# A change to a kernel

A Trainium2 kernel in raw Bass for eight cores. Each change is traced through the code before it is run; then its result is given, and at the end why.

## The inputs

From the reference program:

~~~python
kernel_name = 'mk_recurrent_d1_jaxref_1024_cb2ffc'
def setup_inputs(seed: int = 0):
    np.random.seed(seed)
    _w = jnp.asarray
    def _L0_attn_setup():
        import jax, jax.numpy as jnp
        import numpy as np
        HEAD_DIM = 128
        HIDDEN_DIM = 1024
        B, S = (4, 4096)
        key = jax.random.key(seed)
        k_x, k_q, k_k, k_v, k_o = jax.random.split(key, 5)
        scale = 1.0 / np.sqrt(HIDDEN_DIM)
        return {'x': jax.random.normal(k_x, (B, S, HIDDEN_DIM), dtype=jnp.float32), 'head_dim_mask': jnp.ones((HEAD_DIM,), dtype=jnp.int32), 'w_q': jax.random.normal(k_q, (HIDDEN_DIM, HEAD_DIM), dtype=jnp.float32) * scale, 'w_k': jax.random.normal(k_k, (HIDDEN_DIM, HEAD_DIM), dtype=jnp.float32) * scale, 'w_v': jax.random.normal(k_v, (HIDDEN_DIM, HEAD_DIM), dtype=jnp.float32) * scale, 'w_o': jax.random.normal(k_o, (HEAD_DIM, HIDDEN_DIM), dtype=jnp.float32) * (1.0 / np.sqrt(HEAD_DIM))}
    _L0_attn_in = _L0_attn_setup()
    def _L0_ffn_setup():
        import jax, jax.numpy as jnp
        import numpy as np
        INT4_QMAX = 7.0
        def simulate_quantize_int4(w):
            scale = jnp.max(jnp.abs(w)) / INT4_QMAX
            q = jnp.clip(jnp.round(w / scale), -8.0, 7.0)
            return q * scale
        key = jax.random.key(seed)
        k_x, k_w, k_bias, k_a, k_b = jax.random.split(key, 5)
        d_in, features, rank = (1024, 1024, 16)
        x = jax.random.normal(k_x, (4, 8192, d_in), dtype=jnp.float32)
        kernel = jax.random.normal(k_w, (d_in, features), dtype=jnp.float32)
        bias = jax.random.normal(k_bias, (features,), dtype=jnp.float32)
        a = jax.random.normal(k_a, (d_in, rank), dtype=jnp.float32) * (1.0 / np.sqrt(d_in))
        b = jax.random.normal(k_b, (rank, features), dtype=jnp.float32) * 0.01
        return {'x': x, 'kernel': kernel, 'bias': bias, 'a': a, 'b': b}
    _L0_ffn_in = _L0_ffn_setup()
    _d = {
        "L0_attn_x": _L0_attn_in["x"],
        "L0_attn_head_dim_mask": _L0_attn_in["head_dim_mask"],
        "L0_attn_w_q": _L0_attn_in["w_q"],
        "L0_attn_w_k": _L0_attn_in["w_k"],
        "L0_attn_w_v": _L0_attn_in["w_v"],
        "L0_attn_w_o": _L0_attn_in["w_o"],
        "L0_ffn_kernel": _L0_ffn_in["kernel"],
        "L0_ffn_bias": _L0_ffn_in["bias"],
        "L0_ffn_a": _L0_ffn_in["a"],
        "L0_ffn_b": _L0_ffn_in["b"],
    }
    _x0 = _d["L0_attn_x"]
    _d["L0_attn_x"] = jax.random.normal(jax.random.fold_in(jax.random.key(seed), 1), (16, 2048, 1024), dtype=_x0.dtype)
    del _x0
    return _d
~~~

## The kernel

This version passes the check below. Parts that the changes do not touch are left out, as marked.

~~~python
import contextlib
import numpy as np
import concourse.bass as bass
import concourse.mybir as mybir
from concourse.bass_utils import run_bass_kernel_spmd
F32 = mybir.dt.float32
BF16 = mybir.dt.bfloat16
I32 = mybir.dt.int32
Alu = mybir.AluOpType
Act = mybir.ActivationFunctionType
AX = mybir.AxisListType
NCORES = 8
SEQ_PER_CORE = 2
S = 2048
D = 1024
NTB = S // 128
NG = S // 512
NKC = D // 128
VA = 144
C_ATT = float(np.float32(1.0) / np.sqrt(np.float32(128.0)))
LN_EPS = 1e-5
ROUND = 12582912.0
def build_nc():
    nc = bass.Bass("TRN2", target_bir_lowering=False)
    x_hbm = nc.dram_tensor("x", [SEQ_PER_CORE * S, D], F32, kind="ExternalInput")
    mask_hbm = nc.dram_tensor("mask", [128, 1], I32, kind="ExternalInput")
    wq_hbm = nc.dram_tensor("wq", [D, 128], F32, kind="ExternalInput")
    wk_hbm = nc.dram_tensor("wk", [D, 128], F32, kind="ExternalInput")
    wv_hbm = nc.dram_tensor("wv", [D, 128], F32, kind="ExternalInput")
    wo_hbm = nc.dram_tensor("wo", [128, D], F32, kind="ExternalInput")
    kern_hbm = nc.dram_tensor("kern", [D, D], F32, kind="ExternalInput")
    bias_hbm = nc.dram_tensor("fbias", [1, D], F32, kind="ExternalInput")
    a_hbm = nc.dram_tensor("la", [D, 16], F32, kind="ExternalInput")
    b_hbm = nc.dram_tensor("lb", [16, D], F32, kind="ExternalInput")
    y_hbm = nc.dram_tensor("y", [SEQ_PER_CORE * S, D], F32, kind="ExternalOutput")
    ctx = contextlib.ExitStack()
    def sb(name, shape, dtype):
        return ctx.enter_context(nc.sbuf_tensor(name, shape, dtype))
    def sem(name):
        return ctx.enter_context(nc.semaphore(name))
    identf = sb("identf", [128, 128], F32)
# ... lines 42 to 45 left out
    wo_h = sb("wo_h", [128, D], BF16); wo_l = sb("wo_l", [128, D], BF16)
# ... lines 47 to 67 left out
    xTh = sb("xTh", [128, NKC * S], BF16); xTl = sb("xTl", [128, NKC * S], BF16)
    Qh = sb("Qh", [128, S], BF16); Ql = sb("Ql", [128, S], BF16)
    Kh = sb("Kh", [128, S], BF16); Kl = sb("Kl", [128, S], BF16)
    Vh = sb("Vh", [128, S], BF16); Vl = sb("Vl", [128, S], BF16)
    xat = [sb(f"xat{i}", [128, 512], BF16) for i in range(2)]
    xstk = sb("xstk", [128, S], BF16)
    hTh = sb("hTh", [128, 256], BF16); hTl = sb("hTl", [128, 256], BF16)
    G = [sb(f"G{i}", [128, D], F32) for i in range(2)]
    tanh_sb = sb("tanh_sb", [128, D], F32)
    xio = [sb(f"xio{i}", [128, D], F32) for i in range(2)]
    arena = sb("arena", [128, NKC * D], F32)
    A_sb = [arena[:, i * S:(i + 1) * S] for i in range(2)]
    arena_at = nc.lookup_mloc(arena).addr
    ATh = nc.alloc_sbuf_tensor_at("ATh", [128, 16 * 256], BF16, offset=arena_at + 16384)
    ATl = nc.alloc_sbuf_tensor_at("ATl", [128, 16 * 256], BF16, offset=arena_at + 24576)
    wst = G
    a_st = nc.alloc_sbuf_tensor_at("a_st", [128, 128], F32, offset=nc.lookup_mloc(xio[0]).addr)
    iof = nc.alloc_sbuf_tensor_at("iof", [128, 128], I32, offset=nc.lookup_mloc(xio[0]).addr + 512)
    iop = nc.alloc_sbuf_tensor_at("iop", [128, 128], I32, offset=nc.lookup_mloc(xio[0]).addr + 1024)
    krow = nc.alloc_sbuf_tensor_at("krow", [1, 128], F32, offset=nc.lookup_mloc(xio[0]).addr + 1536)
    onesr = nc.alloc_sbuf_tensor_at("onesr", [1, 128], F32, offset=nc.lookup_mloc(xio[0]).addr + 2048)
    b_st = tanh_sb
    PS = ctx.enter_context(nc.psum_tensor("PS", [128, 2048], F32))
    W = [ctx.enter_context(nc.psum_tensor(f"W{i}", [128, 512], F32)) for i in range(4)]
    ld_x = [sem(f"ld_x{i}") for i in range(4)]
    ld_res = [sem(f"ld_res{i}") for i in range(2)]
    st_y = [sem(f"st_y{i}") for i in range(2)]
    ld_w = [sem(f"ld_w{i}") for i in range(2)]
    ld_wv, ld_wo = sem("ld_wv"), sem("ld_wo")
    ld_k = [sem(f"ld_k{i}") for i in range(4)]
    ld_a, ld_mask, ld_b = sem("ld_a"), sem("ld_mask"), sem("ld_b")
    p_tx = sem("p_tx")
    p_q, p_k, p_va, p_xt = sem("p_q"), sem("p_k"), sem("p_va"), sem("p_xt")
    p_kt, p_kb = sem("p_kt"), sem("p_kb")
    p_s = sem("p_s")
    p_ta = sem("p_ta")
    p_f = sem("p_f")
    p_av, p_wo = sem("p_av"), sem("p_wo")
    v_id, v_ones, v_eps, v_mask, v_wom = (
        sem("v_id"), sem("v_ones"), sem("v_eps"), sem("v_mask"), sem("v_wom"))
    v_amax, v_kmax, v_krow, v_kM, v_krec, v_inv, v_sc, v_is = (
        sem("v_amax"), sem("v_kmax"), sem("v_krow"), sem("v_kM"), sem("v_krec"), sem("v_inv"),
        sem("v_sc"), sem("v_is"))
    v_kr, v_kq, v_bh, v_bst = sem("v_kr"), sem("v_kq"), sem("v_bh"), sem("v_bst")
    v_bn, v_mv, v_xn, v_xl = sem("v_bn"), sem("v_mv"), sem("v_xn"), sem("v_xl")
    v_ql, v_kl, v_vl, v_xal, v_xt = (
        sem("v_ql"), sem("v_kl"), sem("v_vl"), sem("v_xal"), sem("v_xt"))
    v_mx, v_nm, v_al, v_as, v_rc, v_rs = (
        sem("v_mx"), sem("v_nm"), sem("v_al"), sem("v_as"), sem("v_rc"), sem("v_rs"))
    v_g, v_hl, v_w = sem("v_g"), sem("v_hl"), sem("v_w")
    a_ln, a_rstd, a_xh = sem("a_ln"), sem("a_rstd"), sem("a_xh")
    a_qh, a_kh, a_vh, a_xah = sem("a_qh"), sem("a_kh"), sem("a_vh"), sem("a_xah")
    a_exp, a_ah, a_th, a_hh = sem("a_exp"), sem("a_ah"), sem("a_th"), sem("a_hh")
    g_iota, g_set, g_whi, g_wlo, g_ahi, g_alo, g_out = (
        sem("g_iota"), sem("g_set"), sem("g_whi"), sem("g_wlo"), sem("g_ahi"), sem("g_alo"),
        sem("g_out"))
    def xT_of(t, b):
        q = b % NTB
        return t.rearrange("p (c t) -> p c t", t=S)[:, :, q * 128:(q + 1) * 128]
    def xT_chunk(t, c, b):
        q = b % NTB
        return t[:, c * S + q * 128:c * S + (q + 1) * 128]
    def chunks(t):
        return t.rearrange("p (c t) -> p c t", t=128)
    def va_of(psum):
        return psum[:, 0:2 * VA].rearrange("p (i n) -> p i n", i=2)
    def AT_of(t, b, h):
        i = b % 2
        return t.rearrange("p (k q) -> p k q", q=256)[:, 8 * h:8 * h + 8, i * 128:(i + 1) * 128]
    def sync_program(e):
        def x_load(b):
            if b >= 4:
                e.wait_ge(v_xn, b - 3)
            e.dma_start(xin[b % 4][:, :], x_hbm[b * 128:(b + 1) * 128, :]).then_inc(ld_x[b % 4], 16)
        def res_load(b):
            if b == 0:
                e.wait_ge(g_alo, 1)
                e.wait_ge(v_id, 2)
                e.wait_ge(v_kM, 1)
                e.wait_ge(p_kb, 1)
            if b >= 2:
                e.wait_ge(st_y[b % 2], 16 * (b // 2))
            e.dma_start(xio[b % 2][:, :], x_hbm[b * 128:(b + 1) * 128, :]).then_inc(ld_res[b % 2], 16)
        for b in range(NTB):
            x_load(b)
        for s in range(SEQ_PER_CORE):
            b0 = s * NTB
            if s == 0:
                for b in range(NTB, NTB + 4):
                    x_load(b)
            else:
                for b in range(b0 + 4, b0 + NTB):
                    x_load(b)
            res_load(b0)
            res_load(b0 + 1)
            for b in range(b0, b0 + NTB):
                e.wait_ge(g_out, b + 1)
                e.dma_start(y_hbm[b * 128:(b + 1) * 128, :], xio[b % 2][:, :]).then_inc(st_y[b % 2], 16)
                if b + 2 < b0 + NTB:
                    res_load(b + 2)
        for i in range(2):
            e.wait_ge(st_y[i], 16 * NTB)
    def tensor_program(e):
        def x_transposes(b):
            e.wait_ge(v_xn, b + 1)
            h = b % 2
            if b == NTB or b == NTB + 1:
                e.wait_ge(v_al, 2 * (NTB - 1) + h + 1)
            elif b >= 2:
                e.wait_ge(v_xl, b - 1)
            for c in range(NKC):
                mm = e.matmul(PS[:, h * 1024 + c * 128:h * 1024 + (c + 1) * 128],
                              xn[h][:, c * 128:(c + 1) * 128], identf[:, :],
                              start=c % 4 == 0, stop=c % 4 == 3, is_transpose=True)
            mm.then_inc(p_tx, 1)
        def proj(g, w_h, w_l, ps, done):
            gc = (g % NG) * 512
            for c in range(NKC):
                e.matmul(ps[:, :], w_h[:, c * 128:(c + 1) * 128],
                         xTh[:, c * S + gc:c * S + gc + 512], start=c == 0, stop=False)
                e.matmul(ps[:, :], w_l[:, c * 128:(c + 1) * 128],
                         xTh[:, c * S + gc:c * S + gc + 512], start=False, stop=False)
                mm = e.matmul(ps[:, :], w_h[:, c * 128:(c + 1) * 128],
                              xTl[:, c * S + gc:c * S + gc + 512], start=False, stop=c == NKC - 1)
            mm.then_inc(done, 1)
        def v_and_xa(g, i):
            ps = W[2 + i]
            for j in range(2):
                b = g * 4 + 2 * i + j
                out = ps[:, j * VA:(j + 1) * VA]
                for c in range(NKC):
                    hi, lo = va_h[:, c * VA:(c + 1) * VA], va_l[:, c * VA:(c + 1) * VA]
                    e.matmul(out, xT_chunk(xTh, c, b), hi, start=c == 0, stop=False)
                    e.matmul(out, xT_chunk(xTh, c, b), lo, start=False, stop=False)
                    mm = e.matmul(out, xT_chunk(xTl, c, b), hi, start=False, stop=c == NKC - 1)
            mm.then_inc(p_va, 1)
        def xa_transposes(g):
            e.wait_ge(v_xal, 2 * g + 2)
            e.wait_ge(v_kl, g + 1)
            if g == 0:
                e.wait_ge(g_set, 7)
            ps = W[1][:, 0:256].bitcast(BF16)
            for i in range(4):
                mm = e.matmul(ps[:, i * 128:(i + 1) * 128], xat[g % 2][:, i * 128:(i + 1) * 128],
                              identb[:, :], start=True, stop=True, is_transpose=True)
            mm.then_inc(p_xt, 1)
        def scores(b):
            q = b % NTB
            qs = slice(q * 128, (q + 1) * 128)
            for j in range(4):
                ks = slice(j * 512, (j + 1) * 512)
                if q == 0:
                    if j == 0:
                        e.wait_ge(v_ql, (b // NTB + 1) * NG)
                        e.wait_ge(v_kl, (b // NTB + 1) * NG)
                    e.wait_ge(v_xl, b + 15 + j // 2)
                else:
                    e.wait_ge(v_al, 2 * (b - 1) + j // 2 + 1)
                e.matmul(PS[:, ks], Qh[:, qs], Kh[:, ks], start=True, stop=False)
                e.matmul(PS[:, ks], Qh[:, qs], Kl[:, ks], start=False, stop=False)
                mm = e.matmul(PS[:, ks], Ql[:, qs], Kh[:, ks], start=False, stop=True)
                if j % 2 == 1:
                    mm.then_inc(p_s, 1)
        def ffn(b, h):
            q = b % NTB
            if b == 0 and h == 0:
                e.wait_ge(v_kq, NKC)
                e.wait_ge(v_bst, 1)
            if q == 0 and h == 0:
                e.wait_ge(v_xt, (b // NTB + 1) * NG)
            if q > 0:
                e.wait_ge(v_g, 2 * (b - 1) + h + 1)
            ps = W[h][:, :]
            for c in range(NKC):
                mv_ = q_sb[:, c * D + h * 512:c * D + (h + 1) * 512]
                e.matmul(ps, xT_chunk(xTh, c, b), mv_, start=c == 0, stop=False)
                e.matmul(ps, xT_chunk(xTl, c, b), mv_, start=False, stop=False)
            e.matmul(ps, xstk[:, q * 128:(q + 1) * 128], bst[:, h * 512:(h + 1) * 512],
                     start=False, stop=True).then_inc(p_f, 1)
        def a_transposes(b):
            for h in range(2):
                e.wait_ge(a_exp, 2 * b + h + 1)
                for k in range(8 * h, 8 * h + 8):
                    mm = e.matmul(PS[:, k * 128:(k + 1) * 128],
                                  A_sb[b % 2][:, k * 128:(k + 1) * 128], identf[:, :],
                                  start=k % 4 == 0, stop=k % 4 == 3, is_transpose=True)
                mm.then_inc(p_ta, 1)
        def av(p):
            e.wait_ge(v_al, 4 * p + 4)
            if p % 8 == 0:
                e.wait_ge(v_vl, (p // 8 + 1) * 8)
                e.wait_ge(v_xal, (p // 8 + 1) * 8)
            else:
                e.wait_ge(v_w, 4 * p)
            out = W[3][:, 0:256]
            for k in range(16):
                vs, at = slice(k * 128, (k + 1) * 128), slice(k * 256, (k + 1) * 256)
                e.matmul(out, Vh[:, vs], ATh[:, at], start=k == 0, stop=False)
                e.matmul(out, Vl[:, vs], ATh[:, at], start=False, stop=False)
                mm = e.matmul(out, Vh[:, vs], ATl[:, at], start=False, stop=k == 15)
            mm.then_inc(p_av, 1)
        def wo(b):
            i = slice((b % 2) * 128, (b % 2 + 1) * 128)
            for h in range(2):
                hs = slice(h * 512, (h + 1) * 512)
                if h == 0:
                    e.wait_ge(v_hl, b // 2 + 1)
                    if b == 0:
                        e.wait_ge(g_wlo, 4)
                    if b % NTB > 0:
                        e.wait_ge(v_w, 2 * (b - 1) + 1)
                elif b % 2 == 1:
                    e.wait_ge(v_w, 2 * b)
                ps = W[2 + h][:, :]
                e.matmul(ps, hTh[:, i], wo_h[:, hs], start=True, stop=False)
                e.matmul(ps, hTh[:, i], wo_l[:, hs], start=False, stop=False)
                e.matmul(ps, hTl[:, i], wo_h[:, hs], start=False, stop=True).then_inc(p_wo, 1)
        e.wait_ge(v_id, 2)
        for b in range(4):
            x_transposes(b)
        for s in range(SEQ_PER_CORE):
            for it in range(NG):
                g = s * NG + it
# ... lines 291 to 293 left out
                if g == 0:
                    e.wait_ge(g_wlo, 1)
                elif it > 0:
                    e.wait_ge(v_ql, g)
                else:
# ... lines 299 to 307 left out
                elif it > 0:
                    e.wait_ge(v_vl, 2 * g - 1)
                    e.wait_ge(v_xal, 2 * g - 1)
                else:
                    e.wait_ge(v_w, 2 * (s * NTB - 1) + 1)
                v_and_xa(g, 0)
                if nb:
                    x_transposes(nb + 1)
                if s == 0 and it == 1:
                    e.wait_ge(v_kmax, 1)
                    e.wait_ge(v_xt, 1)
                    e.matmul(W[1][0:1, 0:128], kmaxc[:, :], identf[:, :], start=True, stop=True,
                             is_transpose=True).then_inc(p_kt, 1)
                if s == 0 and it == 2:
                    e.wait_ge(v_sc, 1)
                    e.wait_ge(v_ones, 1)
                    e.wait_ge(v_xt, 2)
                    e.matmul(W[1][:, 0:3], onesr[0:1, :], ksc[0:1, 0:3], start=True,
                             stop=True).then_inc(p_kb, 1)
                if it > 0:
                    e.wait_ge(v_vl, 2 * g)
                    e.wait_ge(v_xal, 2 * g)
                elif s > 0:
                    e.wait_ge(v_w, 2 * s * NTB)
                v_and_xa(g, 1)
                if nb:
# ... lines 334 to 338 left out
                else:
                    e.wait_ge(v_xt, g)
                if s == 0 and it == 1:
                    e.wait_ge(v_krow, 1)
                if s == 0 and it == 2:
                    e.wait_ge(v_is, 1)
                proj(g, wk_h, wk_l, W[1], p_k)
                if nb:
                    x_transposes(nb + 3)
            xa_transposes(s * NG + NG - 1)
            b0 = s * NTB
            for b in range(b0, b0 + NTB):
                scores(b)
                if b >= b0 + 2:
                    wo(b - 2)
                ffn(b, 0)
                a_transposes(b)
                ffn(b, 1)
                if b % 2 == 1:
                    av(b // 2)
            if s == 0:
                x_transposes(NTB)
                x_transposes(NTB + 1)
            wo(b0 + NTB - 2)
            wo(b0 + NTB - 1)
            if s == 0:
                x_transposes(NTB + 2)
                x_transposes(NTB + 3)
    def vector_program(e):
        def stats(b):
            e.wait_ge(ld_x[b % 4], 16 * (b // 4 + 1))
            r = b % 8 * 12
            if b >= 8:
                e.wait_ge(v_mv, b - 7)
            for h in range(2):
                e.bn_stats(bnst[:, r + h * 6:r + (h + 1) * 6],
                           xin[b % 4][:, h * 512:(h + 1) * 512]).then_inc(v_bn, 1)
            e.wait_ge(v_bn, 2 * b + 2)
            e.bn_aggr(mv[:, 2 * b:2 * b + 2], bnst[:, r:r + 12]).then_inc(v_mv, 1)
        def normalize(b):
            e.wait_ge(a_rstd, b // 4 + 1)
            if b >= 2:
                e.wait_ge(p_tx, b - 1)
            e.tensor_scalar(xn[b % 2][:, :], xin[b % 4][:, :], mv[:, 2 * b:2 * b + 1],
                            rstd[:, b:b + 1], Alu.subtract, Alu.mult).then_inc(v_xn, 1)
        def x_low(b):
            h = b % 2
            e.wait_ge(a_xh, b + 1)
            e.tensor_tensor(xT_of(xTl, b), chunks(PS[:, h * 1024:(h + 1) * 1024]), xT_of(xTh, b),
                            Alu.subtract).then_inc(v_xl, 1)
        def va_low(g, i):
            n = 2 * g + i + 1
# ... lines 391 to 394 left out
            e.tensor_tensor(Vl[:, tb * 128:(tb + 2) * 128].rearrange("p (i n) -> p i n", i=2),
                            src[:, :, 0:128],
                            Vh[:, tb * 128:(tb + 2) * 128].rearrange("p (i n) -> p i n", i=2),
                            Alu.subtract).then_inc(v_vl, 1)
            xv = xat[g % 2][:, i * 256:(i + 1) * 256].rearrange("p (i n) -> p i n", i=2)
            e.tensor_tensor(xv[:, :, 16:32], src[:, :, 128:144], xv[:, :, 0:16],
                            Alu.subtract).then_inc(v_xal, 1)
        def xa_copy(g):
            gc = (g % NG) * 512
            e.wait_ge(p_xt, g + 1)
            e.tensor_copy(xstk[:, gc:gc + 512], W[1][:, 0:256].bitcast(BF16)).then_inc(v_xt, 1)
        def kernel_max(i):
            e.wait_ge(ld_k[i], 16)
            e.tensor_reduce(km[:, 2 * i:2 * i + 2],
                            arena[:, i * 2048:(i + 1) * 2048].rearrange("p (c n) -> p c n", c=2),
                            AX.X, Alu.max, apply_absolute_value=True).then_inc(v_amax, 1)
        def kernel_chunk(c):
            ch = arena[:, c * D:(c + 1) * D]
            e.tensor_scalar(ch, ch, invsc[:, 0:1], ROUND, Alu.mult, Alu.add).then_inc(v_kr, 1)
            e.wait_ge(v_kr, c + 1)
            e.tensor_scalar(q_sb[:, c * D:(c + 1) * D], ch, ROUND, None,
                            Alu.subtract).then_inc(v_kq, 1)
        def stacked_b():
            e.wait_ge(ld_b, 16 * 5)
            e.tensor_scalar(bst[:, :], b_st[:, :], invsc[:, 0:1], None, Alu.mult).then_inc(v_bh, 1)
            e.wait_ge(v_bh, 1)
            e.scalar_tensor_tensor(bst[32:64, :], b_st[32:64, :], invsc[32:64, 0:1], bst[32:64, :],
                                   Alu.mult, Alu.subtract)
            e.scalar_tensor_tensor(bst[96:128, :], b_st[96:128, :], invsc[96:128, 0:1],
                                   bst[96:128, :], Alu.mult, Alu.subtract).then_inc(v_bst, 1)
        def w_half(b, h):
            e.wait_ge(p_wo, 2 * b + h + 1)
            hs = slice(h * 512, (h + 1) * 512)
            if h == 0:
                e.wait_ge(v_rs, b + 1)
                e.wait_ge(v_g, 2 * b + 2)
            e.scalar_tensor_tensor(G[b % 2][:, hs], W[2 + h][:, :], rs[:, b:b + 1],
                                   G[b % 2][:, hs], Alu.mult, Alu.mult).then_inc(v_w, 1)
        def gate(b, h):
            hs = slice(h * 512, (h + 1) * 512)
            e.wait_ge(a_th, 2 * b + h + 1)
            if h == 0 and b >= 2:
                e.wait_ge(g_out, b - 1)
            if b < 2 and h == 0:
                e.wait_ge(g_wlo, 4)
            e.scalar_tensor_tensor(G[b % 2][:, hs], tanh_sb[:, hs], 1.0, W[h][:, :], Alu.add,
                                   Alu.mult).then_inc(v_g, 1)
        def h_low(p):
            e.wait_ge(a_hh, p + 1)
            e.tensor_tensor(hTl[:, :], W[3][:, 0:256], hTh[:, :], Alu.subtract).then_inc(v_hl, 1)
        e.wait_ge(g_iota, 1)
        e.tensor_tensor(identf[:, :], iof[:, :], iop[:, :], Alu.is_equal).then_inc(v_id, 1)
        e.tensor_tensor(identb[:, :], iof[:, :], iop[:, :], Alu.is_equal).then_inc(v_id, 1)
        e.memset(onesr[:, :], 1.0).then_inc(v_ones, 1)
        e.memset(epsb[:, :], LN_EPS).then_inc(v_eps, 1)
        for b in range(4):
# ... lines 451 to 455 left out
        for s in range(SEQ_PER_CORE):
            b0 = s * NTB
            x_low(b0)
            normalize(b0 + 2)
            x_low(b0 + 1)
            normalize(b0 + 3)
            x_low(b0 + 2)
# ... lines 463 to 470 left out
            for it in range(NG):
# ... lines 472 to 478 left out
                e.scalar_tensor_tensor(Ql[:, qcols], W[0][:, :], C_ATT, Qh[:, qcols], Alu.mult,
                                       Alu.subtract).then_inc(v_ql, 1)
                if nb:
                    x_low(nb)
# ... lines 483 to 516 left out
                e.tensor_tensor(Kl[:, qcols], W[1][:, :], Kh[:, qcols],
                                Alu.subtract).then_inc(v_kl, 1)
                if nb:
                    x_low(nb + 3)
# ... lines 521 to 523 left out
                if s == 0 and it == 2:
                    e.wait_ge(v_is, 1)
                    stacked_b()
                    for c in range(4):
                        kernel_chunk(c)
                if s == 0 and it == 3:
                    for c in range(4, 8):
                        kernel_chunk(c)
            xa_copy(s * NG + NG - 1)
            for b in range(b0, b0 + NTB):
                i = b % 2
                for h in range(2):
                    e.wait_ge(p_s, 2 * b + h + 1)
                    e.tensor_reduce(nm2[:, 2 * i + h:2 * i + h + 1], PS[:, h * 1024:(h + 1) * 1024],
                                    AX.X, Alu.max).then_inc(v_mx, 1)
                e.wait_ge(v_mx, 2 * b + 2)
                e.tensor_reduce(nmax[:, i:i + 1], nm2[:, 2 * i:2 * i + 2], AX.X, Alu.max,
                                negate=True).then_inc(v_nm, 1)
                if b >= b0 + 2:
                    w_half(b - 2, 0)
                    w_half(b - 2, 1)
                gate(b, 0)
                for h in range(2):
                    e.wait_ge(a_ah, 2 * b + h + 1)
                    e.tensor_tensor(AT_of(ATl, b, h), chunks(PS[:, h * 1024:(h + 1) * 1024]),
                                    AT_of(ATh, b, h), Alu.subtract).then_inc(v_al, 1)
                e.tensor_tensor(asum[:, i:i + 1], asum2[:, 2 * i:2 * i + 1],
                                asum2[:, 2 * i + 1:2 * i + 2], Alu.add).then_inc(v_as, 1)
                e.wait_ge(v_as, b + 1)
                e.reciprocal(arec[:, i:i + 1], asum[:, i:i + 1]).then_inc(v_rc, 1)
                e.wait_ge(v_rc, b + 1)
                e.tensor_scalar(rs[:, b:b + 1], arec[:, i:i + 1], invsc[:, 2:3], None,
                                Alu.mult).then_inc(v_rs, 1)
                gate(b, 1)
                if i == 1:
                    h_low(b // 2)
                if s == 0 and b == NTB - 3:
                    for n in range(NTB, NTB + 4):
                        stats(n)
            if s == 0:
                normalize(NTB)
                normalize(NTB + 1)
            for b in (b0 + NTB - 2, b0 + NTB - 1):
                w_half(b, 0)
                w_half(b, 1)
    def scalar_program(e):
        def inv_std(g):
            e.wait_ge(v_mv, 4 * g + 4)
            if g == 0:
                e.wait_ge(v_eps, 1)
            if g > 0:
                e.wait_ge(a_rstd, g)
            var = mv[:, 8 * g:8 * g + 8].rearrange("p (b n) -> p b n", n=2)[:, :, 1]
            e.activation(lnv[:, :], var, Act.Ln, bias=epsb[:, 0:1], scale=1.0).then_inc(a_ln, 1)
            e.wait_ge(a_ln, g + 1)
            e.activation(rstd[:, 4 * g:4 * g + 4], lnv[:, :], Act.Exp, bias=0.0,
                         scale=-0.5).then_inc(a_rstd, 1)
        def x_high(b):
            h = b % 2
            e.wait_ge(p_tx, b + 1)
            e.copy(xT_of(xTh, b), chunks(PS[:, h * 1024:(h + 1) * 1024])).then_inc(a_xh, 1)
        def va_high(g, i):
            tb = (g % NG) * 4 + 2 * i
            src = va_of(W[2 + i])
            e.wait_ge(p_va, 2 * g + i + 1)
            e.copy(Vh[:, tb * 128:(tb + 2) * 128].rearrange("p (i n) -> p i n", i=2),
                   src[:, :, 0:128]).then_inc(a_vh, 1)
            if g >= 2:
                e.wait_ge(p_xt, g - 1)
            elif g == 0 and i == 0:
                e.wait_ge(g_set, 3)
            xv = xat[g % 2][:, i * 256:(i + 1) * 256].rearrange("p (i n) -> p i n", i=2)
            e.copy(xv[:, :, 0:16], src[:, :, 128:144])
            e.copy(xv[:, :, 32:48], src[:, :, 128:144]).then_inc(a_xah, 1)
        e.dma_start(wst[0].rearrange("p (c n) -> p c n", c=NKC),
                    wq_hbm.rearrange("(c p) n -> p c n", p=128)).then_inc(ld_w[0], 16)
# ... lines 600 to 605 left out
        for s in range(SEQ_PER_CORE):
# ... lines 607 to 610 left out
            for it in range(NG):
# ... lines 612 to 625 left out
                e.wait_ge(p_k, g + 1)
                e.copy(Kh[:, qcols], W[1][:, :]).then_inc(a_kh, 1)
                if nb:
                    x_high(nb + 3)
                if it + 2 < NG:
                    inv_std(g + 2)
            for b in range(b0, b0 + NTB):
                i = b % 2
                for h in range(2):
                    if h == 0:
                        e.wait_ge(v_nm, b + 1)
                        if b == 0:
                            e.wait_ge(v_kq, NKC)
                        if b >= 2:
                            e.wait_ge(p_ta, 2 * b - 2)
                            e.wait_ge(v_as, b - 1)
                    e.activation(A_sb[i][:, h * 1024:(h + 1) * 1024],
                                 PS[:, h * 1024:(h + 1) * 1024], Act.Exp, bias=nmax[:, i:i + 1],
                                 scale=1.0,
                                 accum_out=asum2[:, 2 * i + h:2 * i + h + 1]).then_inc(a_exp, 1)
                def gate_tanh(h):
                    hs = slice(h * 512, (h + 1) * 512)
                    e.wait_ge(p_f, 2 * b + h + 1)
                    if b == 0:
                        e.wait_ge(v_bst, 1)
                    else:
                        e.wait_ge(v_g, 2 * b + h - 1)
                    e.activation(tanh_sb[:, hs], W[h][:, :], Act.Tanh, bias=0.0,
                                 scale=invsc[:, 2:3]).then_inc(a_th, 1)
                gate_tanh(0)
                for h in range(2):
                    e.wait_ge(p_ta, 2 * b + h + 1)
                    if i == 0 and h == 0 and b >= 2:
                        e.wait_ge(p_av, b // 2)
                    e.copy(AT_of(ATh, b, h),
                           chunks(PS[:, h * 1024:(h + 1) * 1024])).then_inc(a_ah, 1)
                gate_tanh(1)
                if i == 1:
                    e.wait_ge(p_av, b // 2 + 1)
                    e.copy(hTh[:, :], W[3][:, 0:256]).then_inc(a_hh, 1)
                if s == 0 and b == NTB - 2:
                    inv_std(NG)
    def gpsimd_program(e):
        e.iota(iof[:, :], [[1, 128]], channel_multiplier=0)
        e.iota(iop[:, :], [[0, 128]], channel_multiplier=1).then_inc(g_iota, 1)
        e.memset(b_st[:, :], 0.0).then_inc(g_set, 1)
        e.wait_ge(g_set, 1)
        for r in range(3):
            e.dma_start(b_st[16 * r:16 * r + 16, :], b_hbm[:, :]).then_inc(ld_b, 16)
        for r in (64, 96):
            e.dma_start(b_st[r:r + 1, :], bias_hbm[:, :]).then_inc(ld_b, 16)
        e.wait_ge(ld_w[0], 16)
        e.tensor_copy(wq_h[:, :], wst[0][:, :]).then_inc(g_whi, 1)
        e.wait_ge(g_whi, 1)
        e.tensor_tensor(wq_l[:, :], wst[0][:, :], wq_h[:, :], Alu.subtract).then_inc(g_wlo, 1)
        e.wait_ge(g_wlo, 1)
        e.dma_start(wst[0].rearrange("p (c n) -> p c n", c=NKC),
                    wv_hbm.rearrange("(c p) n -> p c n", p=128)).then_inc(ld_wv, 16)
        e.wait_ge(ld_w[1], 16)
        e.tensor_copy(wk_h[:, :], wst[1][:, :]).then_inc(g_whi, 1)
        e.wait_ge(g_whi, 2)
        e.tensor_tensor(wk_l[:, :], wst[1][:, :], wk_h[:, :], Alu.subtract).then_inc(g_wlo, 1)
        e.wait_ge(g_wlo, 2)
        e.dma_start(wst[1][:, :], wo_hbm[:, :]).then_inc(ld_wo, 16)
        ah = va_h.rearrange("p (c n) -> p c n", n=VA)[:, :, 128:VA]
        al = va_l.rearrange("p (c n) -> p c n", n=VA)[:, :, 128:VA]
        av_ = a_st.rearrange("p (c r) -> p c r", c=NKC)
        e.wait_ge(ld_a, 16)
        e.tensor_copy(ah, av_).then_inc(g_ahi, 1)
        e.wait_ge(g_ahi, 1)
        e.tensor_tensor(al, av_, ah, Alu.subtract).then_inc(g_alo, 1)
        vh = va_h.rearrange("p (c n) -> p c n", n=VA)[:, :, 0:128]
        vl = va_l.rearrange("p (c n) -> p c n", n=VA)[:, :, 0:128]
        e.wait_ge(ld_wv, 16)
        e.tensor_copy(vh, chunks(wst[0])).then_inc(g_whi, 1)
        e.wait_ge(g_whi, 3)
        e.tensor_tensor(vl, chunks(wst[0]), vh, Alu.subtract).then_inc(g_wlo, 1)
        for t in xat:
            tv = t.rearrange("p (i n) -> p i n", i=4)
            e.memset(t[:, :], 0.0).then_inc(g_set, 1)
        e.wait_ge(g_set, 3)
        for t in xat:
            tv = t.rearrange("p (i n) -> p i n", i=4)
            e.memset(tv[:, :, 64:65], 1.0).then_inc(g_set, 1)
            e.memset(tv[:, :, 96:97], 1.0).then_inc(g_set, 1)
        for i in range(4):
            e.dma_start(arena[:, i * 2048:(i + 1) * 2048].rearrange("p (c n) -> p c n", c=2),
                        kern_hbm[i * 256:(i + 1) * 256, :].rearrange("(c p) n -> p c n", p=128)
                        ).then_inc(ld_k[i], 16)
        e.wait_ge(v_wom, 1)
        e.tensor_copy(wo_h[:, :], wst[1][:, :]).then_inc(g_whi, 1)
        e.wait_ge(g_whi, 4)
        e.tensor_tensor(wo_l[:, :], wst[1][:, :], wo_h[:, :], Alu.subtract).then_inc(g_wlo, 1)
        for b in range(SEQ_PER_CORE * NTB):
            e.wait_ge(v_w, 2 * b + 2)
            e.wait_ge(ld_res[b % 2], 16 * (b // 2 + 1))
            e.tensor_tensor(xio[b % 2][:, :], G[b % 2][:, :], xio[b % 2][:, :],
                            Alu.add).then_inc(g_out, 1)
    with ctx:
        with nc.Block() as block:
# ... lines 726 to 731 left out
_NC_CACHE = None
def kernel(L0_attn_x, L0_attn_head_dim_mask, L0_attn_w_q, L0_attn_w_k,
# ... lines 734 to 748 left out
    if _NC_CACHE is None:
        _NC_CACHE = build_nc()
# ... lines 751 to 765 left out
~~~

## The check

Each version is built for the chip and then run in the instruction-level simulator with its race detector on. The run must end, and the outputs must be finite and agree with the reference within bounds. A version can fail by a data race, a semaphore race, a deadlock, NaN or inf, wrong values, a read of memory that it has not written, or a refusal by the build. The simulator fills memory that was never written with NaN and refuses most reads of bytes that still belong to an earlier tile. The race detector takes semaphore waits and drains, with what follows from them, as order. Queue order serves between TensorE's matmuls and transposes, except in the row-tile case below; on another engine it does not order a compute instruction's write after an earlier compute instruction's read, whatever the distance. It also counts as data races, when nothing orders them, two engines on one PSUM bank and 32-partition quadrant, reads included; two matmuls from different row tiles of one tiling mode into one bank and quadrant; and two Pool instructions in which different Q7 cores both read or both write the same 16 partitions, the cores being counted from each operand's start partition. A wait on an engine's compute instruction covers its earlier compute instructions. Most reads of SBUF or PSUM bytes last written under another tensor's name are refused, padding included.

## Change 1, to the kernel above

~~~diff
--- before.py
+++ after.py
@@ -71,15 +71,19 @@
     Vh = sb("Vh", [128, S], BF16); Vl = sb("Vl", [128, S], BF16)
     xat = [sb(f"xat{i}", [128, 512], BF16) for i in range(2)]
     xstk = sb("xstk", [128, S], BF16)
-    hTh = sb("hTh", [128, 256], BF16); hTl = sb("hTl", [128, 256], BF16)
+    hTh = sb("hTh", [128, 128], BF16); hTl = sb("hTl", [128, 128], BF16)
     G = [sb(f"G{i}", [128, D], F32) for i in range(2)]
     tanh_sb = sb("tanh_sb", [128, D], F32)
     xio = [sb(f"xio{i}", [128, D], F32) for i in range(2)]
     arena = sb("arena", [128, NKC * D], F32)
-    A_sb = [arena[:, i * S:(i + 1) * S] for i in range(2)]
     arena_at = nc.lookup_mloc(arena).addr
-    ATh = nc.alloc_sbuf_tensor_at("ATh", [128, 16 * 256], BF16, offset=arena_at + 16384)
-    ATl = nc.alloc_sbuf_tensor_at("ATl", [128, 16 * 256], BF16, offset=arena_at + 24576)
+    A_sb = nc.alloc_sbuf_tensor_at("A_sb", [128, S], F32, offset=arena_at)
+    Ah = nc.alloc_sbuf_tensor_at("Ah", [128, S], BF16, offset=arena_at + 8192)
+    Al = nc.alloc_sbuf_tensor_at("Al", [128, S], BF16, offset=arena_at + 12288)
+    ATh = [nc.alloc_sbuf_tensor_at(f"ATh{i}", [128, S], BF16, offset=arena_at + 16384 + 4096 * i)
+           for i in range(2)]
+    ATl = [nc.alloc_sbuf_tensor_at(f"ATl{i}", [128, S], BF16, offset=arena_at + 24576 + 4096 * i)
+           for i in range(2)]
     wst = G
     a_st = nc.alloc_sbuf_tensor_at("a_st", [128, 128], F32, offset=nc.lookup_mloc(xio[0]).addr)
     iof = nc.alloc_sbuf_tensor_at("iof", [128, 128], I32, offset=nc.lookup_mloc(xio[0]).addr + 512)
@@ -96,11 +100,11 @@
     ld_wv, ld_wo = sem("ld_wv"), sem("ld_wo")
     ld_k = [sem(f"ld_k{i}") for i in range(4)]
     ld_a, ld_mask, ld_b = sem("ld_a"), sem("ld_mask"), sem("ld_b")
+    t_a = [sem(f"t_a{i}") for i in range(2)]
     p_tx = sem("p_tx")
     p_q, p_k, p_va, p_xt = sem("p_q"), sem("p_k"), sem("p_va"), sem("p_xt")
     p_kt, p_kb = sem("p_kt"), sem("p_kb")
     p_s = sem("p_s")
-    p_ta = sem("p_ta")
     p_f = sem("p_f")
     p_av, p_wo = sem("p_av"), sem("p_wo")
     v_id, v_ones, v_eps, v_mask, v_wom = (
@@ -131,9 +135,6 @@
         return t.rearrange("p (c t) -> p c t", t=128)
     def va_of(psum):
         return psum[:, 0:2 * VA].rearrange("p (i n) -> p i n", i=2)
-    def AT_of(t, b, h):
-        i = b % 2
-        return t.rearrange("p (k q) -> p k q", q=256)[:, 8 * h:8 * h + 8, i * 128:(i + 1) * 128]
     def sync_program(e):
         def x_load(b):
             if b >= 4:
@@ -148,6 +149,17 @@
             if b >= 2:
                 e.wait_ge(st_y[b % 2], 16 * (b // 2))
             e.dma_start(xio[b % 2][:, :], x_hbm[b * 128:(b + 1) * 128, :]).then_inc(ld_res[b % 2], 16)
+        def a_transposes(b):
+            for h in range(2):
+                hs = slice(h * 1024, (h + 1) * 1024)
+                e.wait_ge(v_al, 2 * b + h + 1)
+                if b >= 2:
+                    e.wait_ge(p_av, b - 1)
+                e.dma_start_transpose(chunks(ATh[b % 2][:, hs]), Ah[:, hs]).then_inc(t_a[b % 2], 16)
+                e.dma_start_transpose(chunks(ATl[b % 2][:, hs]), Al[:, hs]).then_inc(t_a[b % 2], 16)
+        def y_store(b):
+            e.wait_ge(g_out, b + 1)
+            e.dma_start(y_hbm[b * 128:(b + 1) * 128, :], xio[b % 2][:, :]).then_inc(st_y[b % 2], 16)
         for b in range(NTB):
             x_load(b)
         for s in range(SEQ_PER_CORE):
@@ -158,13 +170,13 @@
             else:
                 for b in range(b0 + 4, b0 + NTB):
                     x_load(b)
-            res_load(b0)
-            res_load(b0 + 1)
             for b in range(b0, b0 + NTB):
-                e.wait_ge(g_out, b + 1)
-                e.dma_start(y_hbm[b * 128:(b + 1) * 128, :], xio[b % 2][:, :]).then_inc(st_y[b % 2], 16)
-                if b + 2 < b0 + NTB:
-                    res_load(b + 2)
+                if b >= b0 + 2:
+                    y_store(b - 2)
+                a_transposes(b)
+                res_load(b)
+            y_store(b0 + NTB - 2)
+            y_store(b0 + NTB - 1)
         for i in range(2):
             e.wait_ge(st_y[i], 16 * NTB)
     def tensor_program(e):
@@ -172,7 +184,7 @@
             e.wait_ge(v_xn, b + 1)
             h = b % 2
             if b == NTB or b == NTB + 1:
-                e.wait_ge(v_al, 2 * (NTB - 1) + h + 1)
+                e.wait_ge(a_exp, 2 * (NTB - 1) + h + 1)
             elif b >= 2:
                 e.wait_ge(v_xl, b - 1)
             for c in range(NKC):
@@ -222,7 +234,7 @@
                         e.wait_ge(v_kl, (b // NTB + 1) * NG)
                     e.wait_ge(v_xl, b + 15 + j // 2)
                 else:
-                    e.wait_ge(v_al, 2 * (b - 1) + j // 2 + 1)
+                    e.wait_ge(a_exp, 2 * (b - 1) + j // 2 + 1)
                 e.matmul(PS[:, ks], Qh[:, qs], Kh[:, ks], start=True, stop=False)
                 e.matmul(PS[:, ks], Qh[:, qs], Kl[:, ks], start=False, stop=False)
                 mm = e.matmul(PS[:, ks], Ql[:, qs], Kh[:, ks], start=False, stop=True)
@@ -244,44 +256,34 @@
                 e.matmul(ps, xT_chunk(xTl, c, b), mv_, start=False, stop=False)
             e.matmul(ps, xstk[:, q * 128:(q + 1) * 128], bst[:, h * 512:(h + 1) * 512],
                      start=False, stop=True).then_inc(p_f, 1)
-        def a_transposes(b):
-            for h in range(2):
-                e.wait_ge(a_exp, 2 * b + h + 1)
-                for k in range(8 * h, 8 * h + 8):
-                    mm = e.matmul(PS[:, k * 128:(k + 1) * 128],
-                                  A_sb[b % 2][:, k * 128:(k + 1) * 128], identf[:, :],
-                                  start=k % 4 == 0, stop=k % 4 == 3, is_transpose=True)
-                mm.then_inc(p_ta, 1)
-        def av(p):
-            e.wait_ge(v_al, 4 * p + 4)
-            if p % 8 == 0:
-                e.wait_ge(v_vl, (p // 8 + 1) * 8)
-                e.wait_ge(v_xal, (p // 8 + 1) * 8)
+        def av(b):
+            e.wait_ge(t_a[b % 2], 64 * (b // 2 + 1))
+            if b % NTB == 0:
+                e.wait_ge(v_vl, (b // NTB + 1) * 8)
+                e.wait_ge(v_xal, (b // NTB + 1) * 8)
             else:
-                e.wait_ge(v_w, 4 * p)
-            out = W[3][:, 0:256]
+                e.wait_ge(v_w, 2 * b)
+                e.wait_ge(v_hl, b)
+            out = W[3][:, 0:128]
             for k in range(16):
-                vs, at = slice(k * 128, (k + 1) * 128), slice(k * 256, (k + 1) * 256)
-                e.matmul(out, Vh[:, vs], ATh[:, at], start=k == 0, stop=False)
-                e.matmul(out, Vl[:, vs], ATh[:, at], start=False, stop=False)
-                mm = e.matmul(out, Vh[:, vs], ATl[:, at], start=False, stop=k == 15)
+                ks = slice(k * 128, (k + 1) * 128)
+                e.matmul(out, Vh[:, ks], ATh[b % 2][:, ks], start=k == 0, stop=False)
+                e.matmul(out, Vl[:, ks], ATh[b % 2][:, ks], start=False, stop=False)
+                mm = e.matmul(out, Vh[:, ks], ATl[b % 2][:, ks], start=False, stop=k == 15)
             mm.then_inc(p_av, 1)
         def wo(b):
-            i = slice((b % 2) * 128, (b % 2 + 1) * 128)
             for h in range(2):
                 hs = slice(h * 512, (h + 1) * 512)
                 if h == 0:
-                    e.wait_ge(v_hl, b // 2 + 1)
+                    e.wait_ge(v_hl, b + 1)
                     if b == 0:
                         e.wait_ge(g_wlo, 4)
                     if b % NTB > 0:
                         e.wait_ge(v_w, 2 * (b - 1) + 1)
-                elif b % 2 == 1:
-                    e.wait_ge(v_w, 2 * b)
                 ps = W[2 + h][:, :]
-                e.matmul(ps, hTh[:, i], wo_h[:, hs], start=True, stop=False)
-                e.matmul(ps, hTh[:, i], wo_l[:, hs], start=False, stop=False)
-                e.matmul(ps, hTl[:, i], wo_h[:, hs], start=False, stop=True).then_inc(p_wo, 1)
+                e.matmul(ps, hTh[:, :], wo_h[:, hs], start=True, stop=False)
+                e.matmul(ps, hTh[:, :], wo_l[:, hs], start=False, stop=False)
+                e.matmul(ps, hTl[:, :], wo_h[:, hs], start=False, stop=True).then_inc(p_wo, 1)
         e.wait_ge(v_id, 2)
         for b in range(4):
             x_transposes(b)
@@ -352,14 +354,14 @@
                 if b >= b0 + 2:
                     wo(b - 2)
                 ffn(b, 0)
-                a_transposes(b)
                 ffn(b, 1)
-                if b % 2 == 1:
-                    av(b // 2)
+                if b > b0:
+                    av(b - 1)
             if s == 0:
                 x_transposes(NTB)
                 x_transposes(NTB + 1)
             wo(b0 + NTB - 2)
+            av(b0 + NTB - 1)
             wo(b0 + NTB - 1)
             if s == 0:
                 x_transposes(NTB + 2)
@@ -439,9 +441,9 @@
                 e.wait_ge(g_wlo, 4)
             e.scalar_tensor_tensor(G[b % 2][:, hs], tanh_sb[:, hs], 1.0, W[h][:, :], Alu.add,
                                    Alu.mult).then_inc(v_g, 1)
-        def h_low(p):
-            e.wait_ge(a_hh, p + 1)
-            e.tensor_tensor(hTl[:, :], W[3][:, 0:256], hTh[:, :], Alu.subtract).then_inc(v_hl, 1)
+        def h_low(b):
+            e.wait_ge(a_hh, b + 1)
+            e.tensor_tensor(hTl[:, :], W[3][:, 0:128], hTh[:, :], Alu.subtract).then_inc(v_hl, 1)
         e.wait_ge(g_iota, 1)
         e.tensor_tensor(identf[:, :], iof[:, :], iop[:, :], Alu.is_equal).then_inc(v_id, 1)
         e.tensor_tensor(identb[:, :], iof[:, :], iop[:, :], Alu.is_equal).then_inc(v_id, 1)
@@ -542,11 +544,14 @@
                 if b >= b0 + 2:
                     w_half(b - 2, 0)
                     w_half(b - 2, 1)
+                for h in range(2):
+                    hs = slice(h * 1024, (h + 1) * 1024)
+                    e.wait_ge(a_ah, 2 * b + h + 1)
+                    if b >= 1:
+                        e.wait_ge(t_a[(b - 1) % 2], 64 * ((b - 1) // 2) + 32 * (h + 1))
+                    e.tensor_tensor(Al[:, hs], A_sb[:, hs], Ah[:, hs],
+                                    Alu.subtract).then_inc(v_al, 1)
                 gate(b, 0)
-                for h in range(2):
-                    e.wait_ge(a_ah, 2 * b + h + 1)
-                    e.tensor_tensor(AT_of(ATl, b, h), chunks(PS[:, h * 1024:(h + 1) * 1024]),
-                                    AT_of(ATh, b, h), Alu.subtract).then_inc(v_al, 1)
                 e.tensor_tensor(asum[:, i:i + 1], asum2[:, 2 * i:2 * i + 1],
                                 asum2[:, 2 * i + 1:2 * i + 2], Alu.add).then_inc(v_as, 1)
                 e.wait_ge(v_as, b + 1)
@@ -555,17 +560,19 @@
                 e.tensor_scalar(rs[:, b:b + 1], arec[:, i:i + 1], invsc[:, 2:3], None,
                                 Alu.mult).then_inc(v_rs, 1)
                 gate(b, 1)
-                if i == 1:
-                    h_low(b // 2)
+                if b > b0:
+                    h_low(b - 1)
                 if s == 0 and b == NTB - 3:
                     for n in range(NTB, NTB + 4):
                         stats(n)
             if s == 0:
                 normalize(NTB)
                 normalize(NTB + 1)
-            for b in (b0 + NTB - 2, b0 + NTB - 1):
-                w_half(b, 0)
-                w_half(b, 1)
+            w_half(b0 + NTB - 2, 0)
+            w_half(b0 + NTB - 2, 1)
+            h_low(b0 + NTB - 1)
+            w_half(b0 + NTB - 1, 0)
+            w_half(b0 + NTB - 1, 1)
     def scalar_program(e):
         def inv_std(g):
             e.wait_ge(v_mv, 4 * g + 4)
@@ -582,6 +589,11 @@
             h = b % 2
             e.wait_ge(p_tx, b + 1)
             e.copy(xT_of(xTh, b), chunks(PS[:, h * 1024:(h + 1) * 1024])).then_inc(a_xh, 1)
+        def h_high(b):
+            e.wait_ge(p_av, b + 1)
+            if b >= 1:
+                e.wait_ge(p_wo, 2 * b)
+            e.copy(hTh[:, :], W[3][:, 0:128]).then_inc(a_hh, 1)
         def va_high(g, i):
             tb = (g % NG) * 4 + 2 * i
             src = va_of(W[2 + i])
@@ -636,10 +648,11 @@
                         e.wait_ge(v_nm, b + 1)
                         if b == 0:
                             e.wait_ge(v_kq, NKC)
+                        if b >= 1:
+                            e.wait_ge(v_al, 2 * b)
                         if b >= 2:
-                            e.wait_ge(p_ta, 2 * b - 2)
                             e.wait_ge(v_as, b - 1)
-                    e.activation(A_sb[i][:, h * 1024:(h + 1) * 1024],
+                    e.activation(A_sb[:, h * 1024:(h + 1) * 1024],
                                  PS[:, h * 1024:(h + 1) * 1024], Act.Exp, bias=nmax[:, i:i + 1],
                                  scale=1.0,
                                  accum_out=asum2[:, 2 * i + h:2 * i + h + 1]).then_inc(a_exp, 1)
@@ -652,19 +665,19 @@
                         e.wait_ge(v_g, 2 * b + h - 1)
                     e.activation(tanh_sb[:, hs], W[h][:, :], Act.Tanh, bias=0.0,
                                  scale=invsc[:, 2:3]).then_inc(a_th, 1)
+                for h in range(2):
+                    hs = slice(h * 1024, (h + 1) * 1024)
+                    e.wait_ge(a_exp, 2 * b + h + 1)
+                    if b >= 1:
+                        e.wait_ge(t_a[(b - 1) % 2], 64 * ((b - 1) // 2) + 32 * (h + 1))
+                    e.copy(Ah[:, hs], A_sb[:, hs]).then_inc(a_ah, 1)
                 gate_tanh(0)
-                for h in range(2):
-                    e.wait_ge(p_ta, 2 * b + h + 1)
-                    if i == 0 and h == 0 and b >= 2:
-                        e.wait_ge(p_av, b // 2)
-                    e.copy(AT_of(ATh, b, h),
-                           chunks(PS[:, h * 1024:(h + 1) * 1024])).then_inc(a_ah, 1)
                 gate_tanh(1)
-                if i == 1:
-                    e.wait_ge(p_av, b // 2 + 1)
-                    e.copy(hTh[:, :], W[3][:, 0:256]).then_inc(a_hh, 1)
+                if b > b0:
+                    h_high(b - 1)
                 if s == 0 and b == NTB - 2:
                     inv_std(NG)
+            h_high(b0 + NTB - 1)
     def gpsimd_program(e):
         e.iota(iof[:, :], [[1, 128]], channel_multiplier=0)
         e.iota(iop[:, :], [[0, 128]], channel_multiplier=1).then_inc(g_iota, 1)
~~~

### Trace

1. The diff, in order.
 - `hTh`, `hTl` shrink from 256 to 128 columns.
 - `A_sb` becomes a single [128, S] F32 tensor at arena+0. `Ah` sits at +8192, `Al` at +12288, `ATh[0..1]` at +16384 and +20480, `ATl[0..1]` at +24576 and +28672.
 - Semaphores `t_a[0..1]` are added; `p_ta` and `AT_of` are removed.
 - sync: gains `a_transposes` (four DMA transposes per block, each +16 on `t_a[b % 2]`) and `y_store`; `res_load` moves into the loop.
 - tensor: the PS waits in `x_transposes` and `scores` change from `v_al` to `a_exp`; the PE transposes go; `av` runs per block on W[3][:, 0:128], one block late; `wo` loses its `h == 1` wait.
 - vector: the `Al` subtraction reads `A_sb` and moves before `gate(b, 0)`; `h_low` runs per block.
 - scalar: gains `h_high`; exp waits on `v_al`; the `Ah` copies wait on `t_a`.

2. Arena bytes. The arena is 8*1024*4 = 32768 bytes per partition. `A_sb` takes 8192, `Ah` and `Al` 4096 each, and each `ATh`/`ATl` tensor 4096, so the last ends at 32768 with no overlap. First writers under the new names: exp for `A_sb`, the scalar copy for `Ah`, the vector subtraction for `Al`, and DMA for `ATh`/`ATl`. All follow `if b == 0: e.wait_ge(v_kq, NKC)`, after the last arena read in `kernel_chunk`; `Al` follows through `a_ah`, the DMAs through `v_al`. This closes.

3. Operands of the transposes. `Ah[:, hs]` is [128, 1024] BF16, and the destination `chunks(ATh[b % 2][:, hs])` is [128, 8, 128]. The Trainium skill allows 2-byte transposes into SBUF, issued from SP, with the partition count a multiple of 16. All transposes go on the SP queue, so there is no second transposing stream. Nothing printed opposes the shapes.

4. PS banks. Does dropping the `v_al` wait let `scores(b)` write PS too early? Its j = 0 and 1 wait `a_exp >= 2(b-1)+1`, and j = 2 and 3 wait 2(b-1)+2. The vector's two max reductions of block b-1 finish before exp(b-1), because exp waits `v_nm >= b`, which follows `v_mx >= 2b`. Nothing else now reads PS in the block loop. For b = 16 and 17, `x_transposes` waits `a_exp` 31 and 32. Closed.

5. `A_sb` single buffering. exp(b) waits `v_al >= 2b`, so both subtractions of b-1 are done. Each of those waited on `a_ah`, so the scalar copies of b-1 are done too. The copy of `Ah` waits `a_exp >= 2b+h+1`. Closed for b = 1 (2), b = 8 (16) and b = 31 (62).

6. W[3] and hTh/hTl. On the tensor queue iteration b has scores(b), wo(b-2), both ffn halves, then av(b-1). av(b-1) waits `v_w >= 2(b-1)`, the W[3] read of w_half(b-2, 1), and `v_hl >= b-1`. wo(b) half 1 writes W[3] after `v_hl >= b+1`, so `h_low(b)` has read it and `a_hh` came earlier. The previous W[3] product was read before av(b) began. The dropped `v_w >= 2 * b` in `wo` is therefore carried by `av`. At b = 16 av uses `v_vl` and `v_xal` 16 instead. `h_high(b)` waits `p_wo >= 2b`, so wo(b-1) has finished with hTh, and with hTl for the `h_low` that follows. Closed.

7. Deadlock, block b = 5.
 - Vector does w_half(3), then `Al(5)`, which needs `a_ah` 11 and 12 and `t_a[0]` up to 192.
 - Sync iteration 4: y_store(2) needs g_out 3, from w_half(2) in vector iteration 4 ahead of `Al(4)`, and the earlier `res_load(2)`. a_transposes(4) then needs `v_al` 9 and 10 and `p_av` 3 (av(2), tensor iteration 3). It progresses.
 - Scalar runs exp(5), the `Ah` copies, both tanh steps, then h_high(4), which needs `p_av` 5: av(4), after ffn(5, 1). That needs `t_a[0]` 192 and `v_w` 8, given by w_half(3, 1) at the head of vector iteration 5. It progresses.
 - Tail: wo(14) needs `v_hl` 15 from iteration 15. w_half(14) gives `v_w` 30, av(15) runs, scalar's h_high(15) follows, then h_low(15), wo(15), w_half(15). No cycle.

8. Output path. `res_load(b)` follows `y_store(b-2)` and waits `st_y[b%2] >= 16*(b//2)`. gpsimd's add of block b waits its `ld_res` count. At most one store or one load per parity is in flight. Closed.

9. `t_a` counts. Each block puts 4 x 16 = 64 on its semaphore: `ATh` h0, `ATl` h0, `ATh` h1, `ATl` h1. `av(b)` waits `64 * (b // 2 + 1)`, a full count. Block b+2's transposes wait `p_av >= b+1`, so av(b) passed its 64 first and the next round cannot leak in. The full waits are sound.

10. Intermediate counts. Scalar and vector wait `t_a[(b - 1) % 2] >= 64 * ((b - 1) // 2) + 32 * (h + 1)`. For b = 1, h = 0 this is `t_a[0] >= 32`. Which increments can meet it? Sync issues the h0 pair after `v_al >= 1`, then the h1 pair after `v_al >= 2` (the `p_av` wait is absent for b = 0). Nothing between the pairs waits on `t_a`. Vector gives `v_al` 2 in block 0, before its block 1 waits, and those waits do not hold sync back. All four transposes can be in flight together on one semaphore.

11. Does queue order close it? The Trainium skill states that completion is not FIFO per issuing engine, and that two DMAs in flight sharing one semaphore can fill an earlier count with the later one's engine increments. So 32 can be made of 16 from `ATh` h0 and 16 from an h1 transpose, with `ATl` h0 unfinished. What follows the wait is a write of `Ah[:, 0:1024]` (scalar) or `Al[:, 0:1024]` (vector), the sources of the h0 transposes. No other wait before those writes covers them: exp(1) waits only `v_al >= 2`, `v_nm >= 2`, and `a_ah` leads back to the same scalar wait.

12. It recurs for every b >= 1: for b = 16, `t_a[1] >= 480` with 512 the full count of block 15. The h = 1 waits are full counts and hold. The kernel's other DMA semaphores either carry one transfer per wait level (`ld_x`, `ld_res`, `ld_k`) or are waited on at the full total (`ld_b` at 80), so this is the first partial wait among concurrent DMAs.

13. Forecast. Buffers, banks and progress all close. The one fault is the partial `t_a` wait at block 1, h = 0, met by different increments; a data race on `Ah`/`Al` would follow from it. It is independent of timing, since it rests on missing order. The remaining doubts are whether DMAs of one queue are credited as ordered, and the builder's reading of the transpose operand. A semaphore race is expected first.

Verdict before the run: it fails with a semaphore race (chance of passing: 17 in 100).

### Result

The version failed with a semaphore race.

~~~text
SemaphoreRace: Activation (I-7256) waits for semaphore $119 t_a0 >= 32, which can be met by SP (I-95) (incremented it to 16), SP (I-96) (incremented it to 32) and also by SP (I-98) (incremented it to 48), SP (I-99) (incremented it to 64): on hardware the wait may pass after either.
~~~

## Trying a fix

Steps 10 and 11 found it: I-7256 on Activation is the block 1, h = 0 wait for t_a0 >= 32; I-95 and I-96 are the h0 transposes, I-98 and I-99 the h1 pair. The vector wait has the same slip; both need the full count.

~~~diff
--- before.py
+++ after.py
@@ -549,5 +549,5 @@
                     e.wait_ge(a_ah, 2 * b + h + 1)
                     if b >= 1:
-                        e.wait_ge(t_a[(b - 1) % 2], 64 * ((b - 1) // 2) + 32 * (h + 1))
+                        e.wait_ge(t_a[(b - 1) % 2], 64 * ((b - 1) // 2 + 1))
                     e.tensor_tensor(Al[:, hs], A_sb[:, hs], Ah[:, hs],
                                     Alu.subtract).then_inc(v_al, 1)
@@ -670,5 +670,5 @@
                     e.wait_ge(a_exp, 2 * b + h + 1)
                     if b >= 1:
-                        e.wait_ge(t_a[(b - 1) % 2], 64 * ((b - 1) // 2) + 32 * (h + 1))
+                        e.wait_ge(t_a[(b - 1) % 2], 64 * ((b - 1) // 2 + 1))
                     e.copy(Ah[:, hs], A_sb[:, hs]).then_inc(a_ah, 1)
                 gate_tanh(0)
~~~

Every t_a wait now asks for all four transposes of its block. Block b + 1 uses the same semaphore as b - 1 only after av(b - 1), which has passed the same full count. No cycle appears: the transposes of b - 1 need v_al up to 2b and p_av b - 2, both given without block b's copies. What remains is a hidden fault, above all the chunk order that the DMA transpose writes. Chance of passing: 77 in 100.

The patched version passed the check.

The pass confirms that the partial count was the fault and that the full count brings no deadlock or second fault in the simulator; it was not run on a chip. The patch cures the fault but adds more order than needed: at h = 0 both writers also wait for the h = 1 pair, which gives up the overlap of the halves, and their h = 1 wait repeats it. A semaphore per half, in `a_transposes`, would keep that overlap.

## Why change 1 failed

The rule comes from the Trainium skill's DMA page: DMAs in flight on one semaphore can fill an earlier count, and completion is not FIFO per issuing engine. Before the change the transposes were matmuls on one engine, counted by `p_ta`, so a lower count named the first half.

A chip would be exposed: the wait could pass while an h = 0 transpose still reads `Ah[:, 0:1024]`, which the copy then overwrites (not run).

The trace in hindsight. The forecast before the run was right, by the right cause. Steps 10 and 11 decided it.

Step 12 is false for its own example. The numbers are right, since block 16, h = 0 waits 64 * 7 + 32 = 480 with 512 full, but that wait is already covered. The scalar program runs `h_high(15)` first, which waits for `p_av` 16, and `av(15)` gives that only after `t_a[1]` 512. The vector program is covered through `h_low(15)` and `a_hh` 16. The fault recurs at the other blocks from 1 on, where `h_high(b - 1)` comes after the copies.

Recounted, these hold: `av(b)` waits 64 * (b // 2 + 1), a full count; the arena ends at 28672 + 4096 = 32768.

The result settles step 13's first doubt for this wait: the increments of transposes of one SP queue on one semaphore are not credited as ordered. The patched version's pass also answers the operand doubt, since it keeps `chunks(ATh[b % 2][:, hs])`, and supports steps 4 to 8. Step 11's further race on `Ah`/`Al` is a consequence of the same wait; the full counts remove it.

To carry over. When DMAs replace engine work and several share a semaphore, check for every wait that each increment it does not count is ordered after the wait or after the increments that it counts, or that an earlier wait has already covered them all. Otherwise a partial count does not name which DMA finished, even on one queue. Waiting for the full count, or giving each group its own semaphore, meets the rule.
